# A change to a kernel

A Trainium2 kernel in Tile for eight cores. Each change is traced through the code before it is run; then its result is given, and at the end why.

## The reference

~~~python
import numpy as np
import jax
import jax.numpy as jnp
def _softmax(x, axis=-1):
    return jax.nn.softmax(x, axis=axis)
def _gelu(x):
    return jax.nn.gelu(x, approximate=True)
def _silu(x):
    return jax.nn.silu(x)
def _sigmoid(x):
    return jax.nn.sigmoid(x)
def _layernorm(x, axis=-1, eps=1e-05):
    m = jnp.mean(x, axis=axis, keepdims=True)
    v = jnp.var(x, axis=axis, keepdims=True)
    return (x - m) / jnp.sqrt(v + eps)
def _scatter_add(tgt, idx, src, axis=0):
    return tgt.at[idx].add(src)
def _segment_sum(src, seg, n):
    return jax.ops.segment_sum(src, seg, n)
kernel_name = 'mk_seq_preln_d1_jaxref_r4_0fe826'
def setup_float32(seed: int=0):
    np.random.seed(seed)
    _w = jnp.asarray
    def _L0_attn_setup():
        import jax, jax.numpy as jnp
        import numpy as np
        N_HEADS = 16
        key = jax.random.key(0)
        ks = jax.random.split(key, 6)
        B, C, E = (2, 512, 256)
        s = 1.0 / np.sqrt(E)
        return {'x': jax.random.normal(ks[0], (B, C, E), jnp.float32), 'Wq': jax.random.normal(ks[1], (E, E), jnp.float32) * s, 'Wk': jax.random.normal(ks[2], (E, E), jnp.float32) * s, 'Wv': jax.random.normal(ks[3], (E, E), jnp.float32) * s, 'Wo': jax.random.normal(ks[4], (E, E), jnp.float32) * s, 'bo': jnp.zeros((E,), jnp.float32)}
    _L0_attn_in = _L0_attn_setup()
    def _L0_ffn_setup():
        import jax, jax.numpy as jnp
        import numpy as np
        BLOCK_SIZE = 32
        FP6_E2M3_MAX = 7.5
        def _build_fp6_e2m3_grid():
            vals = set()
            for bits in range(64):
                s = bits >> 5 & 1
                e = bits >> 3 & 3
                m = bits & 7
                v = m / 8.0 if e == 0 else (1.0 + m / 8.0) * 2.0 ** (e - 1)
                vals.add(-v if s else v)
            return np.array(sorted(vals), dtype=np.float32)
        _GRID = jnp.asarray(_build_fp6_e2m3_grid())
        def _nearest_on_grid(x, grid):
            idx = jnp.clip(jnp.searchsorted(grid, x), 0, grid.shape[0] - 1)
            idx_lo = jnp.maximum(idx - 1, 0)
            v_hi = grid[idx]
            v_lo = grid[idx_lo]
            return jnp.where(jnp.abs(x - v_lo) <= jnp.abs(x - v_hi), v_lo, v_hi)
        def _mx_quantize(t, eps=1e-30):
            rows, K = t.shape
            blocks = t.reshape(rows, K // BLOCK_SIZE, BLOCK_SIZE)
            scales = jnp.maximum(jnp.max(jnp.abs(blocks), axis=-1) / FP6_E2M3_MAX, eps)
            q = _nearest_on_grid(blocks / scales[..., None], _GRID)
            return (q, scales)
        key = jax.random.key(0)
        k1, k2, k3 = jax.random.split(key, 3)
        x = jax.random.normal(k1, (8, 2048, 256), dtype=jnp.float32)
        weight = jax.random.normal(k2, (256, 256), dtype=jnp.float32) * 0.02
        bias = jax.random.normal(k3, (256,), dtype=jnp.float32) * 0.02
        return {'x': x, 'weight': weight, 'bias': bias}
    _L0_ffn_in = _L0_ffn_setup()
    _d = {'L0_attn_x': _L0_attn_in['x'], 'L0_attn_Wq': _L0_attn_in['Wq'], 'L0_attn_Wk': _L0_attn_in['Wk'], 'L0_attn_Wv': _L0_attn_in['Wv'], 'L0_attn_Wo': _L0_attn_in['Wo'], 'L0_attn_bo': _L0_attn_in['bo'], 'L0_ffn_weight': _L0_ffn_in['weight'], 'L0_ffn_bias': _L0_ffn_in['bias']}
    _x0 = _d['L0_attn_x']
    _d['L0_attn_x'] = jax.random.normal(jax.random.fold_in(jax.random.key(0), 1), (4, 2048, 256), dtype=_x0.dtype)
    del _x0
    return _d
def reference_float32(L0_attn_x, L0_attn_Wq, L0_attn_Wk, L0_attn_Wv, L0_attn_Wo, L0_attn_bo, L0_ffn_weight, L0_ffn_bias):
    def _L0_attn_ref(x, Wq, Wk, Wv, Wo, bo):
        import jax, jax.numpy as jnp
        import numpy as np
        N_HEADS = 16
        B, C, E = x.shape
        H = N_HEADS
        D = E // H
        q = (x @ Wq).reshape(B, C, H, D).transpose(0, 2, 1, 3)
        k = (x @ Wk).reshape(B, C, H, D).transpose(0, 2, 1, 3)
        v = (x @ Wv).reshape(B, C, H, D).transpose(0, 2, 1, 3)
        scores = jnp.einsum('bhqd,bhkd->bhqk', q, k)
        causal = jnp.tril(jnp.ones((C, C), dtype=bool))
        scores = jnp.where(causal, scores, -jnp.inf)
        attn = jax.nn.softmax(scores / jnp.sqrt(jnp.float32(E)), axis=-1)
        ctx = jnp.einsum('bhqk,bhkd->bhqd', attn, v)
        ctx = ctx.transpose(0, 2, 1, 3).reshape(B, C, E)
        return ctx @ Wo + bo
    def _L0_ffn_ref(x, weight, bias):
        import jax, jax.numpy as jnp
        import numpy as np
        BLOCK_SIZE = 32
        FP6_E2M3_MAX = 7.5
        def _build_fp6_e2m3_grid():
            vals = set()
            for bits in range(64):
                s = bits >> 5 & 1
                e = bits >> 3 & 3
                m = bits & 7
                v = m / 8.0 if e == 0 else (1.0 + m / 8.0) * 2.0 ** (e - 1)
                vals.add(-v if s else v)
            return np.array(sorted(vals), dtype=np.float32)
        _GRID = jnp.asarray(_build_fp6_e2m3_grid())
        def _nearest_on_grid(x, grid):
            idx = jnp.clip(jnp.searchsorted(grid, x), 0, grid.shape[0] - 1)
            idx_lo = jnp.maximum(idx - 1, 0)
            v_hi = grid[idx]
            v_lo = grid[idx_lo]
            return jnp.where(jnp.abs(x - v_lo) <= jnp.abs(x - v_hi), v_lo, v_hi)
        def _mx_quantize(t, eps=1e-30):
            rows, K = t.shape
            blocks = t.reshape(rows, K // BLOCK_SIZE, BLOCK_SIZE)
            scales = jnp.maximum(jnp.max(jnp.abs(blocks), axis=-1) / FP6_E2M3_MAX, eps)
            q = _nearest_on_grid(blocks / scales[..., None], _GRID)
            return (q, scales)
        batch_shape = x.shape[:-1]
        in_features = x.shape[-1]
        x2 = x.astype(jnp.float32).reshape(-1, in_features)
        w2 = weight.astype(jnp.float32)
        xq, xs = _mx_quantize(x2)
        wq, ws = _mx_quantize(w2)
        xd = (xq * xs[..., None]).reshape(x2.shape)
        wd = (wq * ws[..., None]).reshape(w2.shape)
        out = xd @ wd.T + bias
        return out.reshape(*batch_shape, -1)
    x = L0_attn_x
    x = x + _L0_attn_ref(_layernorm(x, axis=-1), L0_attn_Wq, L0_attn_Wk, L0_attn_Wv, L0_attn_Wo, L0_attn_bo)
    x = x + _L0_ffn_ref(_layernorm(x, axis=-1), L0_ffn_weight, L0_ffn_bias)
    return x
_drawn_inputs = setup_float32
def setup_float32(seed=0):
    import zlib
    import numpy as np
    out = dict(_drawn_inputs(seed))
    spreads = {'L0_attn_bo': (0.0, 0.1)}
    factors = {'L0_ffn_bias': 2.938}
    for name, (base, spread) in spreads.items():
        noise = np.random.default_rng([zlib.crc32(name.encode()), seed]).standard_normal(out[name].shape)
        drawn = base * np.exp(spread * noise) if base else spread * noise
        out[name] = jnp.asarray(drawn.astype(out[name].dtype))
    for name, factor in factors.items():
        out[name] = (out[name] * factor).astype(out[name].dtype)
    return out
def setup_inputs():
    return {k: jnp.asarray(v).astype(jnp.bfloat16) for k, v in setup_float32(0).items()}
def reference(**inputs):
    out = reference_float32(**{k: v.astype(jnp.float32) for k, v in inputs.items()})
    return jax.tree.map(lambda v: v.astype(jnp.bfloat16), out)
~~~

## The kernel

This version passes the check below. Parts that the changes do not touch are left out, as marked.

~~~python
from concourse import mybir
import concourse.bass as bass
from concourse.kernels.custom_comms.mesh import tile_mesh_allgather_device
A = mybir.AluOpType
F = mybir.dt.float32
B = mybir.dt.bfloat16
I = mybir.dt.int32
AF = mybir.ActivationFunctionType
X = mybir.AxisListType.X
ET = mybir.EngineType
GROUPS = [list(range(8))]
NT = 16
EPS = 1e-5
VW = 18
CHUNKS = [[0, 1], [2, 3], [4, 5], [6], [7]]
LAG = 3
PE_PART = "pe"
NWARM = 8
SUM_MIN, SUM_MAX = 1e-18, 1e18
def input_shard_spec():
    return {"L0_attn_x": (("core_a", "core_b"), None, None)}
def kernel(tc, ins, outs):
# ... lines 23 to 27 left out
    with (
        tc.sbuf_pool(name="cst", bufs=1) as cp,
        tc.psum_pool(name="ps", bufs=1) as pp,
    ):
        wk = tc.sbuf_pool(name="wk", bufs=2)
# ... lines 33 to 35 left out
        xall = cp.tile([128, NT, 256], B, name="xall")
        xv = x[0].rearrange("(t r) e -> r t e", r=128)
        w = {n: cp.tile([128, 2, 258 if n == "o" else 256], B, name="w" + n) for n in "qkvo"}
        wfs = cp.tile([128, 2, 256], B, name="wfs")
# ... lines 40 to 48 left out
        bo1 = cp.tile([128, 1, 258], B, name="bo1")
        nc.vector.memset(bo1[:], 0.0)
        nc.sync.dma_start(out=bo1[0:1, 0, 0:256], in_=bo[:].rearrange("(o n) -> o n", o=1))
        bf1 = cp.tile([128, 1, 256], B, name="bf1")
        nc.vector.memset(bf1[:], 0.0)
        nc.sync.dma_start(out=bf1[0:1, 0], in_=bf[:].rearrange("(o n) -> o n", o=1))
        par = nc.sync.snap(nc.sync.partition_id() % 2)
        qpar = nc.tensor.snap(nc.tensor.partition_id() % 2)
        mpar = nc.gpsimd.snap(nc.gpsimd.partition_id() % 2)
        xq = cp.tile([128, 8, 256], B, name="xq")
        xqv = x[0].rearrange("(u i h) e -> i h u e", u=8, h=2)
        nc.sync.dma_start(out=xq[:], in_=xqv[:, bass.ds(par, 1), :, :])
        scratch = cp.tile([128, 512], B, name="scratch")
        nc.vector.memset(scratch[:], 0.0)
        ident = cp.tile([128, 128], B, name="ident")
        nc.gpsimd.memset(ident[:], 0.0)
        nc.gpsimd.affine_select(out=ident[:], in_=ident[:], compare_op=A.not_equal, fill=1.0, base=0,
                                pattern=[[-1, 128]], channel_multiplier=1)
        pm = cp.tile([128, 2], F, name="pm")
        it = cp.tile([128, 1], I, name="it")
# ... lines 69 to 72 left out
        epsc = cp.tile([128, 1], F, name="epsc")
        nc.vector.memset(epsc[:], EPS)
        tri = cp.tile([128, 2, 64], B, name="tri")
# ... lines 76 to 78 left out
        mask = cp.tile([128, 64], B, name="mask")
        nc.gpsimd.tensor_copy(mask[:], tri[:, bass.ds(mpar, 1), :].rearrange("p o q -> p (o q)"))
        ones = cp.tile([128, 128], B, name="ones")
        nc.gpsimd.memset(ones[:], 0.0)
        nc.gpsimd.memset(ones[0:1, :], 1.0)
        vaug = cp.tile([128, NT, 16, VW], B, name="vaug")
        nc.gpsimd.memset(vaug[:, 0:4, :, 16:18], 1.0)
        phs = []
        for i in range(6):
            ph = cp.tile([128, 2, 2, 2, 128], B, name=f"ph{i}")
# ... lines 89 to 91 left out
        xnT = cp.tile([128, 2, NT * 128], B, name="xnT")
        kT = cp.tile([128, 2, NT * 128], B, name="kT")
        qT = cp.tile([128, 2, 2, 1024], B, name="qT")
        xT2 = xnT[:].rearrange("p e (i h) -> p e i h", h=2)
        def stats(g):
            st = wp.tile([128, 4, 6], F, name="st")
            mv = wp.tile([128, 4, 2], F, name="mv", bufs=3)
            for i in range(4):
                nc.vector.bn_stats(st[:, i], xall[:, 4 * g + i])
            for i in range(4):
                nc.vector.bn_aggr(mv[:, i], st[:, i])
            return mv
        def normed(g, mv, rs):
            xn = wp.tile([128, 4, 256], B, name="xn")
            for i in range(4):
                nc.vector.tensor_scalar(xn[:, i], xall[:, 4 * g + i], mv[:, i, 0:1], rs[:, i : i + 1],
                                        op0=A.subtract, op1=A.mult)
            return xn
        def transposed(g, xn):
            tp = pp.tile([128, 2, 512], B, name="tp", tag="m", bufs=1)
            for i in range(4):
                for e in range(2):
                    nc.tensor.transpose(tp[:, e, 128 * i : 128 * i + 128],
                                        xn[:, i, 128 * e : 128 * e + 128], ident[:])
            return tp
        def k_mm(g, m, ps):
            cs = slice(512 * g, 512 * g + 512)
            for e in range(2):
                nc.tensor.matmul(ps, lhsT=w["k"][:, e, 128 * m : 128 * m + 128], rhs=xnT[:, e, cs],
                                 start=e == 0, stop=e == 1)
        def q_mm(g, m, ps):
            for e in range(2):
                nc.tensor.matmul(ps, lhsT=w["q"][:, e, 128 * m : 128 * m + 128],
                                 rhs=xT2[:, e, 256 * g : 256 * g + 256, bass.ds(qpar, 1)], start=e == 0, stop=e == 1)
        def q_evac(g, hp, ms, ps):
            nc.vector.tensor_scalar(qT[:, hp, ms, 256 * g : 256 * g + 256], ps, pm[:, hp : hp + 1], None, op0=A.mult)
        def v_mm(g, t2, ps):
            for i in range(2):
                t = 4 * g + 2 * t2 + i
                for e in range(2):
                    nc.tensor.matmul(ps[:, i], lhsT=xnT[:, e, 128 * t : 128 * t + 128], rhs=w["v"][:, e],
                                     start=e == 0, stop=e == 1)
        def v_evac(g, t2, ps):
            t = 4 * g + 2 * t2
            nc.vector.tensor_copy(vaug[:, t : t + 2, :, 0:16], ps.rearrange("p t (h d) -> p t h d", d=16))
        def first_stage():
            cs = slice(0, 512)
            warm = pp.tile([128, 512], F, name="warm", tag="s", bufs=3)
            for i in range(NWARM):
                nc.tensor.matmul(warm[:], lhsT=scratch[:, 0:128], rhs=scratch[:], start=True, stop=True)
            st = wp.tile([128, 4, 6], F, name="st")
            mv = wp.tile([128, 4, 2], F, name="mv", bufs=3)
            rss = [wp.tile([128, 2], F, name=f"rs0_{j}") for j in range(2)]
            def root(j):
                for i in (2 * j, 2 * j + 1):
                    nc.vector.bn_aggr(mv[:, i], st[:, i])
                nc.scalar.activation(rss[j][:], mv[:, 2 * j : 2 * j + 2, 1], AF.Sqrt, bias=epsc[:])
            xns = [wp.tile([128, 256], B, name=f"xn0_{i}", bufs=1) for i in range(4)]
            def norm(i):
                nc.vector.tensor_scalar(xns[i][:], xall[:, i], mv[:, i, 0:1], rss[i // 2][:, i % 2 : i % 2 + 1],
                                        op0=A.subtract, op1=A.mult)
# ... lines 153 to 159 left out
            dummy = wp.tile([128, 1], F, name="dummy")
# ... lines 161 to 166 left out
            tps = [pp.tile([128, 512], B, name="tp0", tag=t, bufs=1) for t in ("m", "ctx")]
            for i in range(4):
                for e in range(2):
                    nc.tensor.transpose(tps[e][:, 128 * i : 128 * i + 128], xns[i][:, 128 * e : 128 * e + 128], ident[:])
            nc.vector.tensor_copy(xnT[:, 0, cs], tps[0][:])
            nc.scalar.copy(xnT[:, 1, cs], tps[1][:])
            psk = pp.tile([128, 512], F, name="psk0", tag="s", bufs=3)
            k_mm(0, 0, psk[:])
            nc.scalar.copy(kT[:, 0, cs], psk[:])
            psq = pp.tile([128, 256], F, name="psq0", tag="s", bufs=3)
            q_mm(0, 0, psq[:])
            st = wp.tile([128, 4, 6], F, name="st")
            mv1 = wp.tile([128, 4, 2], F, name="mv", bufs=3)
# ... lines 180 to 188 left out
        def second_stage(mv):
            psk = pp.tile([128, 512], F, name="psk1", tag="m", bufs=1)
            k_mm(0, 1, psk[:])
            psq = pp.tile([128, 256], F, name="psq1", tag="ctx", bufs=1)
            q_mm(0, 1, psq[:])
            vh, t = newton_start(mv[:, :, 1], 4)
            rs = wp.tile([128, 4], F, name="rs")
# ... lines 196 to 200 left out
            psv = [pp.tile([128, 2, 256], F, name="psv0", tag=t, bufs=1) for t in ("m", "ctx")]
# ... lines 202 to 208 left out
        def newton_start(var, n):
            vh = wp.tile([128, n], F, name=f"rs_v{n}")
            nc.vector.tensor_scalar(vh[:], var, 1.0, EPS, op0=A.mult, op1=A.add)
            t = wp.tile([128, n], I, name=f"rs_t{n}")
            nc.vector.tensor_single_scalar(t[:], vh[:].bitcast(I), 1, op=A.logical_shift_right)
            nc.vector.tensor_scalar(t[:], t[:], -1.0, 1597463007.0, op0=A.mult, op1=A.add)
            return vh, t
        def newton_end(y, vh, t, n):
            cur = t[:].bitcast(F)
            for i in range(2):
                a = wp.tile([128, n], F, name=f"rs_a{n}")
                nc.gpsimd.tensor_tensor(a[:], cur, cur, op=A.mult)
                nc.gpsimd.tensor_tensor(a[:], a[:], vh[:], op=A.mult)
                nc.gpsimd.tensor_scalar(a[:], a[:], -0.5, 1.5, op0=A.mult, op1=A.add)
                nc.gpsimd.tensor_tensor(y, cur, a[:], op=A.mult)
                cur = y
        def stage_in(g):
            st = wp.tile([128, 4, 6], F, name="st")
            mv = wp.tile([128, 4, 2], F, name="mv", bufs=3)
# ... lines 228 to 233 left out
            rs = wp.tile([128, 4], F, name="rs")
# ... lines 235 to 240 left out
        def project_in(g, xn):
# ... lines 242 to 246 left out
            psq = pp.tile([128, 2, 256], F, name="psq", tag="m", bufs=1)
# ... lines 248 to 250 left out
            qr = wp.tile([128, 2, 256], B, name="qr")
            nc.vector.tensor_copy(qr[:], psq[:])
            for hp in range(2):
                (nc.vector if g == 1 else nc.gpsimd).tensor_scalar(
                    qT[:, hp, :, 256 * g : 256 * g + 256], qr[:], pm[:, hp : hp + 1], 0.0, op0=A.mult, op1=A.add)
            scored.add(("q", g))
            for m in range(2):
                yield PE_PART
                ps = pp.tile([128, 512], F, name="psk", tag="m", bufs=1)
# ... lines 260 to 263 left out
            for t2 in range(2):
                yield PE_PART
                ps = pp.tile([128, 2, 256], F, name="psv", tag="m", bufs=1)
# ... lines 267 to 273 left out
        def pool_done(ns):
            pool_free[0] = max(pool_free[0], clock[0]) + ns
            return pool_free[0] - clock[0] + 800
        def blocks(v):
            return v.rearrange("p (b k) -> p b k", k=32)
        def scales(v, n, tag):
            bm = wp.tile([128, 8 * n], F, name=f"{tag}bm{n}")
            nc.vector.tensor_reduce(bm[:], blocks(v), axis=X, op=A.max, apply_absolute_value=True)
            return bm
        def quantize(eng, v, n, bm, rs, rs75, xd, tag):
            for _ in quantized(eng, v, n, bm, rs, rs75, xd, tag):
                pass
        def quantized(eng, v, n, bm, rs, rs75, xd, tag):
            sc = wp.tile([128, 8 * n], F, name=f"{tag}sc{n}")
            ri = wp.tile([128, 8 * n], F, name=f"{tag}ri{n}")
            if rs is None:
                nc.vector.tensor_scalar(sc[:], bm[:], 1.0 / 7.5, 1e-30, op0=A.mult, op1=A.max)
                nc.vector.reciprocal(ri[:], sc[:])
            else:
                for i in range(n):
                    cs = slice(8 * i, 8 * i + 8)
# ... lines 295 to 299 left out
            t = wp.tile([128, 256 * n], F, name=f"{tag}t{n}")
# ... lines 301 to 303 left out
            c = wp.tile([128, 256 * n], F, name=f"{tag}c{n}")
            nc.vector.tensor_single_scalar(c[:].bitcast(I), t[:].bitcast(I), 0x7F800000, op=A.bitwise_and)
            nc.vector.tensor_scalar(c[:], c[:], 1.0, 1.5 * 2.0**20, op0=A.max, op1=A.mult)
            u = wp.tile([128, 256 * n], F, name=f"{tag}u{n}")
# ... lines 308 to 311 left out
        wdT = cp.tile([128, 2, 256], B, name="wdT")
        def stage_w():
            wv = wp.tile([128, 512], F, name="wv")
            nc.gpsimd.tensor_copy(wv[:], wfs[:].rearrange("p m n -> p (m n)"))
            yield pool_done(1500), False, False, 2800, 0
            wd = wp.tile([128, 512], B, name="wd")
# ... lines 318 to 320 left out
            tp = pp.tile([128, 2, 2, 128], B, name="tpw", tag="m", bufs=1)
            for m in range(2):
                for e in range(2):
                    nc.tensor.transpose(tp[:, e, m], wd[:, 256 * m + 128 * e : 256 * m + 128 * e + 128], ident[:])
            yield 0, True, True, 400, 0
            nc.vector.tensor_copy(wdT[:].rearrange("p e (m n) -> p e m n", m=2), tp[:])
            scored.add("wd")
        every = cp.tile([128, 8, 8, 256], B, name="every")
        oh = out.rearrange("n (u i h) e -> u h i n e", u=8, h=2)
        ov = out.rearrange("n (u i h) e -> u i n (h e)", u=8, h=2)
        ctxs = [cp.tile([128, 256], B, name=f"ctxs{i}") for i in range(8)]
        def ctx_T(us, es, cT):
            n = len(us)
            tp = pp.tile([128, len(es), n, 128], B, name=f"tpc{n}", tag="m", bufs=1)
            for j, e in enumerate(es):
                for i, u in enumerate(us):
                    nc.tensor.transpose(tp[:, j, i], ctxs[u][:, 128 * e : 128 * e + 128], ident[:])
            return lambda: nc.vector.tensor_copy(
                cT[:, es[0] : es[-1] + 1].rearrange("p e (n q) -> p e n q", n=n), tp[:])
        def project(ps, i, lhs, wt, bias):
            for e in range(2):
                nc.tensor.matmul(ps[:, i], lhsT=lhs[:, e, 128 * i : 128 * i + 128], rhs=wt[:, e, 0:256],
                                 start=e == 0, stop=False)
            nc.tensor.matmul(ps[:, i], lhsT=ones[:], rhs=bias[:, 0, 0:256], start=False, stop=True)
        def projected(n, lhs, wt, bias, cost):
            yield PE_PART
            ps = pp.tile([128, n, 256], F, name=f"pso{n}", tag="m", bufs=1)
            for i in range(n):
                if i:
                    yield 0, True, True, 0, 640
                    yield PE_PART
                project(ps, i, lhs, wt, bias)
            yield 0, True, True, cost, 0
            return ps
        def post_in(us, ps):
            n = len(us)
            x1 = wp.tile([128, n, 256], F, name=f"x1_{n}", bufs=3)
            nc.vector.tensor_tensor(x1[:], ps[:], xq[:, us[0] : us[-1] + 1], op=A.add)
            st = wp.tile([128, n, 6], F, name=f"st2_{n}")
            mv = wp.tile([128, n, 2], F, name=f"mv2_{n}")
            for i in range(n):
                nc.vector.bn_stats(st[:, i], x1[:, i])
            for i in range(n):
                nc.vector.bn_aggr(mv[:, i], st[:, i])
            return x1, mv
        def centred(x1, mv, n):
            xc = wp.tile([128, 256 * n], F, name=f"xc{n}")
            for i in range(n):
                nc.vector.tensor_scalar(xc[:, 256 * i : 256 * i + 256], x1[:, i], mv[:, i, 0:1], None,
                                        op0=A.subtract)
            return xc, scales(xc[:], n, "qx")
        def post_out(us, xd, x1):
            n = len(us)
            yield PE_PART
            tp = pp.tile([128, 2, n, 128], B, name=f"tpx{n}", tag="m", bufs=1)
            for i in range(n):
                for e in range(2):
                    nc.tensor.transpose(tp[:, e, i], xd[:, 256 * i + 128 * e : 256 * i + 128 * e + 128], ident[:])
            yield 0, True, True, 200 * n, 640
            xT = wp.tile([128, 2, n * 128], B, name=f"xT{n}")
            nc.vector.tensor_copy(xT[:].rearrange("p e (n q) -> p e n q", n=n), tp[:])
            ps = yield from projected(n, xT, wdT, bf1, 400 * n)
            mine = wp.tile([128, n, 256], B, name=f"mine{n}")
            nc.vector.tensor_tensor(mine[:], ps[:], x1[:], op=A.add)
            send(us, mine)
        def send(us, mine):
            for i, u in enumerate(us):
                tile_mesh_allgather_device(tc, every[:, u], mine[:, i], "R p f -> S p R f", replica_groups=GROUPS)
                nc.sync.dma_start(out=ov[u], in_=every[:, u].rearrange("p (n h) e -> p n (h e)", h=2))
        def post(us):
# ... lines 391 to 394 left out
            cT = wp.tile([128, 2, n * 128], B, name=f"cT{n}")
# ... lines 396 to 400 left out
            rs = wp.tile([128, 2, n], F, name=f"rs2_{n}")
# ... lines 402 to 406 left out
            xc, bm = centred(x1, mv, n)
            yield 600 + pool_done(2400) - (800 if n == 1 else 1800), False, False, 600 + 500 * n, 0
            xd = wp.tile([128, 256 * n], B, name=f"xd{n}")
            parts = quantized(nc.vector, xc[:], n, bm, rs[:, 0], rs[:, 1], xd[:], "qx")
# ... lines 411 to 418 left out
        cT_tail = cp.tile([128, 2, 128], B, name="cT_tail")
        xqa = cp.tile([128, 1, 258], B, name="xqa")
        def stage_m():
            nc.gpsimd.tensor_copy(xqa[:, 0, 0:256], xq[:, 7])
            for i, (t, p, n) in enumerate(((w["o"], 128, 2), (bo1, 1, 1), (xqa, 128, 1))):
                sm = wp.tile([p, n], F, name=f"mean_s{i}")
                t = t[0:p]
                nc.vector.tensor_reduce(sm[:], t[:, :, 0:256], axis=X, op=A.add)
                nc.gpsimd.tensor_scalar(sm[:], sm[:], -1.0 / 256, 0.0, op0=A.mult, op1=A.add)
                nc.gpsimd.tensor_copy(t[:, :, 256], sm[:])
                hi = wp.tile([p, n], F, name=f"mean_h{i}")
                nc.gpsimd.tensor_copy(hi[:], t[:, :, 256])
                nc.gpsimd.tensor_tensor(t[:, :, 257], sm[:], hi[:], op=A.subtract)
                yield pool_done(1200), False, False, 800, 0
        def tail_mm(px, lhsT, rhs, last=False):
            nc.tensor.matmul(px[:, 0:257], lhsT=lhsT, rhs=rhs[:, 0:257], start=False, stop=False,
                             skip_group_check=True)
            nc.tensor.matmul(px[:, 256:257], lhsT=lhsT, rhs=rhs[:, 257:258], start=False, stop=last,
                             skip_group_check=True)
        def tail_a(us):
            yield PE_PART
            copy = ctx_T(us, (0,), cT_tail)
            yield 0, True, True, 200, 0
            copy()
            yield 0, False, False, 0, 900
            yield PE_PART
            px = ctx_of["px"]
            tail_mm(px, ident[:], xqa[:, 0])
            tail_mm(px, ones[:], bo1[:, 0])
            tail_mm(px, cT_tail[:, 0], w["o"][:, 0])
        def tail_b(us):
            dummy = wp.tile([128, 1], F, name="dummy")
            nc.scalar.activation(dummy[:], epsc[:], AF.Sqrt)
            ctx_T(us, (1,), cT_tail)()
            px = ctx_of["px"]
            tail_mm(px, cT_tail[:, 1], w["o"][:, 1], last=True)
            nm = wp.tile([128, 1], F, name="nm")
            last_ok()
            xc = wp.tile([128, 256], F, name="xc1")
            nc.vector.tensor_copy(nm[:], px[:, 256:257])
            nc.vector.tensor_scalar(xc[:], px[:, 0:256], px[:, 256:257], None, op0=A.add)
            sq = wp.tile([128, 256], F, name="sq")
            sd = wp.tile([128, 3], F, name="sd")
            nc.scalar.activation(sq[:], px[:, 0:256], AF.Square, bias=nm[:], accum_out=sd[:, 0:1])
            nc.scalar.activation(sd[:, 1:2], sd[:, 0:1], AF.Sqrt, bias=epsc[:], scale=1.0 / 256)
            x1 = wp.tile([128, 1, 256], F, name="x1_1", bufs=3)
            nc.scalar.copy(x1[:, 0], px[:, 0:256])
            bm = scales(xc[:], 1, "qx")
            nc.vector.tensor_single_scalar(bm[:], bm[:], 1.0 / 7.5, op=A.mult)
            sc = wp.tile([128, 8], F, name="qxsc1")
            nc.vector.scalar_tensor_tensor(sc[:], in0=sd[:, 1:2].broadcast_to([128, 8]), scalar=1e-30, in1=bm[:],
                                           op0=A.mult, op1=A.max)
            ri = wp.tile([128, 8], F, name="qxri1")
            nc.vector.reciprocal(ri[:], sc[:])
            t = wp.tile([128, 256], F, name="qxt1")
            nc.vector.tensor_tensor(blocks(t[:]), blocks(xc[:]), ri[:].unsqueeze(2).broadcast_to([128, 8, 32]),
                                    op=A.mult)
            rs = wp.tile([128, 1], F, name="rs_tail")
            nc.vector.reciprocal(rs[:], sd[:, 1:2])
            c = wp.tile([128, 256], F, name="qxc1")
            nc.vector.tensor_single_scalar(c[:].bitcast(I), t[:].bitcast(I), 0x7F800000, op=A.bitwise_and)
            nc.vector.tensor_scalar(sc[:], sc[:], rs[:], None, op0=A.mult)
            nc.vector.tensor_scalar(c[:], c[:], 1.0, 1.5 * 2.0**20, op0=A.max, op1=A.mult)
            u = wp.tile([128, 256], F, name="qxu1")
            xd = wp.tile([128, 256], B, name="xd1")
            ps = pp.tile([128, 256], F, name="psf_tail", tag="m", bufs=1)
            sides = (slice(0, 128), slice(128, 256))
            for cs in sides:
                nc.tensor.matmul(ps[:, cs], lhsT=ones[:], rhs=bf1[:, 0, cs], start=True, stop=False,
                                 skip_group_check=True)
            xT = wp.tile([128, 2, 128], B, name="xT1")
            parts = ((nc.vector, 0, 8),)
            for op in (A.add, A.subtract):
                for eng, b0, b1 in parts:
                    cs = slice(32 * b0, 32 * b1)
                    eng.tensor_tensor(u[:, cs], (t if op == A.add else u)[:, cs], c[:, cs], op=op)
            for eng, b0, b1 in ((nc.vector, 0, 4), (nc.vector, 4, 8)):
                cs = slice(32 * b0, 32 * b1)
                eng.tensor_tensor(blocks(xd[:, cs]), blocks(u[:, cs]),
                                  sc[:, b0:b1].unsqueeze(2).broadcast_to([128, b1 - b0, 32]), op=A.mult)
            count_ok()
            for e in range(2):
                tp = pp.tile([128, 128], B, name="tpx_tail", tag="s", bufs=3)
                nc.tensor.transpose(tp[:], xd[:, 128 * e : 128 * e + 128], ident[:])
                (nc.scalar.copy if e == 0 else nc.vector.tensor_copy)(xT[:, e], tp[:])
            mine = wp.tile([128, 1, 256], B, name="mine1")
            for e, cs in ((0, sides[0]), (0, sides[1]), (1, sides[0]), (1, sides[1])):
                nc.tensor.matmul(ps[:, cs], lhsT=xT[:, e], rhs=wdT[:, e, cs], start=False, stop=e == 1,
                                 skip_group_check=True)
            for cs in sides:
                nc.vector.tensor_tensor(mine[:, 0, cs], ps[:, cs], x1[:, 0, cs], op=A.add)
            halves = [slice(0, 64), slice(64, 128)]
            with tc.collective(replica_groups=GROUPS, shared_outs=[every[rows, 7] for rows in halves], sems=2) as cc:
                for rows, sem in zip(halves, cc.sems):
                    cc.remote_dma_broadcast_einops(every[rows, 7], mine[rows, 0], remote_sem=sem,
                                                   repeat="R p f -> S p R f")
                for rows, sem in zip(halves, cc.sems):
                    cc.wait_inc(sem, 16, acquire=[every[rows, 7]])
            for rows, eng in zip(halves, (nc.sync, nc.sync)):
                eng.dma_start(out=ov[7, rows], in_=every[rows, 7].rearrange("p (n h) e -> p n (h e)", h=2))
            yield 0, True, False, 0, 0
        rounds = []
        for c, qts in enumerate(CHUNKS):
            nq = len(qts)
            for m in range(2):
                hc = 128 * nq
                pieces = [("half", hc)]
                for hp in range(2):
                    full = []
                    for t in range(2 * qts[-1] + 1):
                        f = min(q for q in qts if 2 * q >= t)
                        full.append(("full", 128 * (qts[-1] + 1 - f), hp, t, f))
                    pieces += sorted(full, key=lambda s: -s[1] if c < len(CHUNKS) - 1 else -s[3])
                if c < len(CHUNKS) - 1 and (c or m == 0):
                    pieces = pieces[1:] + pieces[:1]
                cur = []
                n0 = len(rounds)
                for p in pieces + [None]:
                    if p is None or sum(q[1] for q in cur) + p[1] > 512:
                        rounds.append(dict(c=c, m=m, qts=qts, pieces=cur, cols=sum(q[1] for q in cur)))
                        cur = []
                    cur.append(p)
                rounds[n0]["first"] = True
                rounds[-1]["last"] = True
        phc = [0]
        def emit_S(rd):
            m, qts = rd["m"], rd["qts"]
            rd["S"] = [pp.tile([128, 2, 512], F, name="S", tag="s", bufs=3) for _ in range(2)]
            mm, col = [], 0
            for p in rd["pieces"]:
                if p[0] == "half":
                    for hp in range(2):
                        for q in qts:
                            mm.append((hp, 2 * q + 1, col, 128 * q + 64, 64))
                            col += 64
                else:
                    _, n, hp, t, f = p
                    mm.append((hp, t, col, 128 * f, n))
                    col += n
            for hp, t, col, q0, n, s in [p + (s,) for p in mm for s in range(4)]:
                nc.tensor.matmul(
                    rd["S"][s // 2][:, s % 2, col : col + n],
                    lhsT=kT[32 * s : 32 * s + 32, m, 128 * t : 128 * t + 128],
                    rhs=qT[32 * s : 32 * s + 32, hp, m, q0 : q0 + n],
                    start=True, stop=True, skip_group_check=True)
        def runs(rd):
            out, col = [], 0
            for p in rd["pieces"]:
                if p[0] == "half" or not out or out[-1][0] == "half":
                    out.append([p[0], col, 0])
                out[-1][2] += p[1]
                col += p[1]
            return out
        def emit_exp(rd):
            nq = len(rd["qts"])
            rd["P"], rd["H"] = [], []
            for pr in range(2):
                S = rd["S"][pr]
                rd["P"].append(wp.tile([128, 2, 512], B, name="P", bufs=10))
                for kind, c0, n in runs(rd):
                    if kind == "half":
                        rd["H"].append(phs[phc[0] % len(phs)])
                        phc[0] += 1
                        nc.scalar.activation(
                            rd["H"][pr][:, :, :, 0:nq, 64:128],
                            S[:, :, c0 : c0 + n].rearrange("p s (h q k) -> p s h q k", h=2, q=nq),
                            AF.Exp, scale=1.0 / 16.0)
                    else:
                        nc.scalar.activation(rd["P"][pr][:, :, c0 : c0 + n], S[:, :, c0 : c0 + n],
                                             AF.Exp, scale=1.0 / 16.0)
        def emit_masks(rd):
            eng = nc.vector if rd["c"] else nc.gpsimd
            nq = len(rd["qts"])
            for pr in range(2):
                col = 0
                for p in rd["pieces"]:
                    if p[0] == "half":
                        for s in range(2):
                            pv = rd["H"][pr][:, s, :, 0:nq, 64:128]
                            eng.tensor_tensor(
                                pv, pv, mask[:].unsqueeze(1).unsqueeze(1).broadcast_to([128, 2, nq, 64]), op=A.mult)
                    elif p[3] == 2 * p[4]:
                        pv = rd["P"][pr][:, :, col : col + 64]
                        nc.vector.tensor_tensor(pv, pv, mask[:].unsqueeze(1).broadcast_to([128, 2, 64]), op=A.mult)
                    col += p[1]
        ctx_of = {}
        def emit_PV(rd):
            c, m, qts = rd["c"], rd["m"], rd["qts"]
            nq = len(qts)
            first, last = rd.get("first", False), rd.get("last", False)
            if first:
                tail = c == len(CHUNKS) - 1 and m == 1
                t = pp.tile([128, 136 * nq + (258 if tail else 0)], F, name="ctx", tag="ctx", bufs=1)
                ctx_of[0] = t[:, 0 : 136 * nq].rearrange("p (n h d) -> p n h d", h=8, d=17)
                if tail:
                    ctx_of["px"] = t[:, 136 * nq :]
            ctx = ctx_of[0]
            todo = []
            for s in range(4):
                col = 0
                for p in rd["pieces"]:
                    if p[0] == "half":
                        for hp in range(2):
                            for i, q in enumerate(qts):
                                todo.append((i, 2 * s + hp, 2 * q + 1, rd["H"][s // 2][:, s % 2, hp, i, :]))
                    else:
                        for k in range(p[1] // 128):
                            lhsT = rd["P"][s // 2][:, s % 2, col + 128 * k : col + 128 * k + 128]
                            todo.append((p[4] - qts[0] + k, 2 * s + p[2], p[3], lhsT))
                    col += p[1]
            for i, hh, t, lhsT in todo:
                nc.tensor.matmul(ctx[:, i, hh, :], lhsT=lhsT, rhs=vaug[:, t, 8 * m + hh, 0:17],
                                 start=first, stop=last, skip_group_check=True)
                first = False
            if last:
                ri = ris[:, qts[0] : qts[-1] + 1, m]
                nc.vector.reciprocal(ri, ctx[:, :, :, 16])
                for i, q in enumerate(qts):
                    nc.vector.tensor_tensor(
                        ctxs[q][:, 128 * m : 128 * m + 128].rearrange("p (h d) -> p h d", d=16), ctx[:, i, :, 0:16],
                        ri[:, i].unsqueeze(2).broadcast_to([128, 8, 16]), op=A.mult)
                if c == len(CHUNKS) - 1:
                    if m == 0:
                        bg.append(Bg(early_ok()))
                    bg.append(Bg((tail_b if m else tail_a)(qts)))
                elif m == 1:
                    bg.append(Bg(post(qts)))
        ris = cp.tile([128, 8, 2, 8], F, name="ris")
        okp = cp.tile([128, 2], F, name="okp")
        okb = cp.tile([128, 16], B, name="okb")
        ok_all = cp.tile([128, 8, 16], B, name="ok_all")
        ok_sum = cp.tile([1, 1], I, name="ok_sum")
        ones_c = cp.tile([128, 1], B, name="ones_c")
        def sums_ok(eng, ri, out, n):
            ge = wp.tile([128, n], F, name=f"ok_ge{n}")
            eng.tensor_single_scalar(ge[:], ri, SUM_MIN, op=A.is_ge)
            le = wp.tile([128, n], F, name=f"ok_le{n}")
            eng.tensor_single_scalar(le[:], ri, SUM_MAX, op=A.is_le)
            eng.tensor_tensor(ge[:], ge[:], le[:], op=A.mult)
            nc.vector.tensor_reduce(out, ge[:], axis=X, op=A.min)
        def early_ok():
            nc.gpsimd.memset(ones_c[:], 1.0)
            sums_ok(nc.gpsimd, ris[:].rearrange("p u m h -> p (u m h)")[:, 0:120], okp[:, 0:1], 120)
            yield 0, False, False, 0, 0
        def last_ok():
            sums_ok(nc.gpsimd, ris[:, 7, 1, :], okp[:, 1:2], 8)
            nc.gpsimd.tensor_tensor(okb[:], okp[:, 0:1].broadcast_to([128, 16]), okp[:, 1:2].broadcast_to([128, 16]),
                                    op=A.mult)
            tile_mesh_allgather_device(tc, ok_all[:], okb[:], "R p f -> S p R f", replica_groups=GROUPS)
        def count_ok():
            ps = pp.tile([1, 8], F, name="ps_ok", tag="s", bufs=3)
            nc.tensor.matmul(ps[:], lhsT=ones_c[:], rhs=ok_all[:, :, 0], start=True, stop=True)
            sm = wp.tile([1, 1], F, name="ok_s")
            nc.vector.tensor_reduce(sm[:], ps[:], axis=X, op=A.add)
            nc.vector.tensor_copy(ok_sum[:], sm[:])
        def shifted():
            nonlocal wp
            with tc.sbuf_pool(name="slow", bufs=1) as sp:
                wp = sp
                kall = sp.tile([128, 2049], I, name="kall")
                nc.gpsimd.iota(kall[:], pattern=[[1, 2049]], base=-1, channel_multiplier=0)
                kp = sp.tile([128, 2048], F, name="kp")
                nc.gpsimd.tensor_copy(kp[:], kall[:, bass.ds(1 - mpar, 2048)])
                tok_i = sp.tile([128, 1], I, name="tok_i")
                nc.gpsimd.iota(tok_i[:], pattern=[[0, 1]], base=0, channel_multiplier=2)
                tok = sp.tile([128, 1], F, name="tok")
                nc.vector.tensor_copy(tok[:], tok_i[:])
                mines = sp.tile([128, 8, 256], B, name="mines")
                with tc.For_i(0, 8) as u:
                    hide = sp.tile([128, 2048], F, name="hide")
                    nc.vector.tensor_scalar(hide[:], kp[:], tok[:], -1e30, op0=A.is_gt, op1=A.mult)
                    cs = sp.tile([128, 256], B, name="slow_ctx")
                    with tc.For_i(0, 4) as hm:
                        qs = sp.tile([128, 1, 128], B, name="slow_q")
                        m, hp = hm % 2, hm // 2
                        nc.vector.tensor_copy(qs[:], qT[:].rearrange("p a b n -> p (a b) n")[:, bass.ds(hm, 1),
                                                                                            bass.ds(u * 128, 128)])
                        ks = sp.tile([128, 1, 2048], B, name="slow_k")
                        nc.vector.tensor_copy(ks[:], kT[:, bass.ds(hm % 2, 1), :])
                        for sl in range(4):
                            rows = slice(32 * sl, 32 * sl + 32)
                            S = sp.tile([128, 2048], F, name="slow_S", bufs=2)
                            for j in range(2):
                                ps = pp.tile([128, 1024], F, name="slow_ps", tag="s", bufs=3)
                                for k in range(2):
                                    c0 = 1024 * j + 512 * k
                                    nc.tensor.matmul(ps[:, 512 * k : 512 * k + 512],
                                                     lhsT=qs[rows, 0, :],
                                                     rhs=ks[rows, 0, c0 : c0 + 512], start=True, stop=True)
                                nc.vector.tensor_tensor(S[:, 1024 * j : 1024 * j + 1024], ps[:],
                                                        hide[:, 1024 * j : 1024 * j + 1024], op=A.add)
                            mx = sp.tile([128, 1], F, name="slow_mx")
                            nc.vector.tensor_reduce(mx[:], S[:], axis=X, op=A.max)
                            nc.vector.tensor_single_scalar(mx[:], mx[:], -1.0 / 16.0, op=A.mult)
                            P = sp.tile([128, 2048], B, name="slow_P", bufs=2)
                            nc.scalar.activation(P[:], S[:], AF.Exp, bias=mx[:], scale=1.0 / 16.0)
                            tp = pp.tile([128, 2048], B, name="slow_tp", tag="s", bufs=3)
                            for t in range(NT):
                                nc.tensor.transpose(tp[:, 128 * t : 128 * t + 128], P[:, 128 * t : 128 * t + 128],
                                                    ident[:])
                            PT = sp.tile([128, 2048], B, name="slow_PT", bufs=2)
                            nc.vector.tensor_copy(PT[:], tp[:])
                            ctx = pp.tile([128, 17], F, name="slow_pv", tag="ctx", bufs=1)
                            for t in range(NT):
                                nc.tensor.matmul(ctx[:], lhsT=PT[:, 128 * t : 128 * t + 128], rhs=vaug[:, t, bass.ds(8 * m + 2 * sl + hp, 1), 0:17],
                                                 start=t == 0, stop=t == NT - 1)
                            ri = sp.tile([128, 1], F, name="slow_ri")
                            nc.vector.reciprocal(ri[:], ctx[:, 16:17])
                            nc.vector.tensor_scalar(cs[:, bass.ds(128 * m + 32 * sl + 16 * hp, 16)], ctx[:, 0:16], ri[:], None, op0=A.mult)
                    nc.vector.tensor_single_scalar(tok[:], tok[:], 256.0, op=A.add)
                    def turned(v, name):
                        tp = pp.tile([128, 2, 128], B, name=name + "p", tag="m", bufs=1)
                        for e in range(2):
                            nc.tensor.transpose(tp[:, e], v[:, 128 * e : 128 * e + 128], ident[:])
                        r = sp.tile([128, 2, 128], B, name=name)
                        nc.vector.tensor_copy(r[:], tp[:])
                        return r
                    cT = turned(cs, "slow_cT")
                    ps = pp.tile([128, 1, 256], F, name="slow_po", tag="m", bufs=1)
                    project(ps, 0, cT, w["o"], bo1)
                    x1 = sp.tile([128, 1, 256], F, name="slow_x1")
                    nc.vector.tensor_tensor(x1[:], ps[:], xq[:, bass.ds(u, 1), :], op=A.add)
                    st = sp.tile([128, 6], F, name="slow_st")
                    mv = sp.tile([128, 1, 2], F, name="slow_mv")
                    nc.vector.bn_stats(st[:], x1[:, 0])
                    nc.vector.bn_aggr(mv[:, 0], st[:])
                    rs = sp.tile([128, 2], F, name="slow_rs")
                    vh, tt = newton_start(mv[:, :, 1], 1)
                    newton_end(rs[:, 0:1], vh, tt, 1)
                    nc.vector.tensor_single_scalar(rs[:, 1:2], rs[:, 0:1], 1.0 / 7.5, op=A.mult)
                    xc, bm = centred(x1, mv, 1)
                    xd = sp.tile([128, 256], B, name="slow_xd")
                    quantize(nc.vector, xc[:], 1, bm, rs[:, 0:1], rs[:, 1:2], xd[:], "qx")
                    xT = turned(xd, "slow_xT")
                    ps = pp.tile([128, 1, 256], F, name="slow_po", tag="m", bufs=1)
                    project(ps, 0, xT, wdT, bf1)
                    nc.vector.tensor_tensor(mines[:, bass.ds(u, 1), :], ps[:], x1[:], op=A.add)
                ev = every[:].rearrange("p u r f -> p (u r f)").rearrange("p (r u f) -> p r u f", r=8, u=8)
                tile_mesh_allgather_device(tc, ev.rearrange("p r u f -> p r (u f)"),
                                           mines[:].rearrange("p u f -> p (u f)"), "R p f -> S p R f",
                                           replica_groups=GROUPS)
                for u in range(8):
                    for h in range(2):
                        nc.sync.dma_start(out=oh[u, h],
                                          in_=ev[:, :, u].rearrange("p (n h) f -> p n h f", h=2)[:, :, h, :])
        class Bg:
            def __init__(self, gen):
                self.gen, self.ready, self.bank, self.cost, self.pe, self.half = gen, 0, True, 400, 400, False
        bg = []
        holder = [None]
        def begin(item):
            try:
                got = next(item.gen)
            except StopIteration:
                got = None
                bg.remove(item)
            item.half = got == PE_PART
            if item.half:
                holder[0] = item
            elif got is None:
                holder[0] = None if holder[0] is item else holder[0]
            else:
                delay, item.bank, hold, item.cost, item.pe = got
                item.ready = clock[0] + delay
                holder[0] = item if hold else (None if holder[0] is item else holder[0])
        def step(item):
            begin(item)
            if item.half:
                begin(item)
        credit = [0.0, 0.0]
        def begin_bg(near):
            done, halves = [], []
            while min(credit) > 0:
                for item in sorted(bg, key=lambda i: not i.bank):
                    if (item.ready <= clock[0] and (holder[0] in (None, item) or not item.bank)
                            and item not in done and (item.cost < 1800 or not near)):
                        done.append(item)
                        credit[0] -= item.cost
# ... lines 797 to 800 left out
                        break
                else:
                    break
            return halves
# ... lines 805 to 810 left out
        def finish_holder(but):
            while holder[0] not in (None, but):
                step(holder[0])
        def last_stage(rd):
            return max(max(rd["qts"]) // 2 if p[0] == "half" else p[3] // 4 for p in rd["pieces"])
        def require(what):
            item = stages.get(what[1])
            if what not in scored:
                for i in bg:
                    if i.half:
                        begin(i)
                finish_holder(item)
                while what not in scored:
                    step(item)
        def pv(rd):
            require(("v", last_stage(rd)))
            emit_PV(rd)
        for r, rd in enumerate(rounds):
# ... lines 829 to 838 left out
            if r == 2:
                stages[1] = Bg(second)
                bg.append(stages[1])
            if rd["c"] == 0 and r >= 3:
                begin(stages[1])
                halves = [stages[1]] if stages[1].half else []
            elif rd["c"]:
                for i, n in enumerate((1500 if rd["c"] < 3 else 2000, 800)):
                    credit[i] = min(credit[i] + n * rd["cols"] / 512, n)
                halves = begin_bg(any(q.get("last") for q in rounds[max(r - LAG, 0) : r - LAG + 2]))
# ... lines 849 to 871 left out
~~~

## The check

Each version is built for the chip and then run in the instruction-level simulator with its race detector on. The run must end, and the outputs must be finite and agree with the reference within bounds. A version can fail by a data race, a semaphore race, a deadlock, NaN or inf, wrong values, a read of memory that it has not written, or a refusal by the build. The simulator fills memory that was never written with NaN and refuses most reads of bytes that still belong to an earlier tile. Tile gives a tile its slot at its first write; tiles of one tag take their slots in the order in which the code first writes them, while other ready work may be reordered; a deadlock over slots is found when the kernel is built. The race detector takes semaphore waits and drains, with what follows from them, as order. Queue order serves between TensorE's matmuls and transposes, except in the row-tile case below; on another engine it does not order a compute instruction's write after an earlier compute instruction's read, whatever the distance. It also counts as data races, when nothing orders them, two engines on one PSUM bank and 32-partition quadrant, reads included; two matmuls from different row tiles of one tiling mode into one bank and quadrant; and two Pool instructions in which different Q7 cores both read or both write the same 16 partitions, the cores being counted from each operand's start partition. A wait on an engine's compute instruction covers its earlier compute instructions. Most reads of SBUF or PSUM bytes last written under another tensor's name are refused, padding included.

## Change 1, to the kernel above

~~~diff
--- before.py
+++ after.py
@@ -608,11 +608,16 @@
             first, last = rd.get("first", False), rd.get("last", False)
             if first:
                 tail = c == len(CHUNKS) - 1 and m == 1
-                t = pp.tile([128, 136 * nq + (258 if tail else 0)], F, name="ctx", tag="ctx", bufs=1)
+                t = pp.tile([128, 512], F, name="ctx", tag="ctx", bufs=1)
+                ctx_of["warm"] = t[:, 272:512]
                 ctx_of[0] = t[:, 0 : 136 * nq].rearrange("p (n h d) -> p n h d", h=8, d=17)
                 if tail:
-                    ctx_of["px"] = t[:, 136 * nq :]
+                    ctx_of["px"] = t[:, 136 * nq : 136 * nq + 258]
             ctx = ctx_of[0]
+            if c == 0 and m == 0:
+                for _ in range(4):
+                    nc.tensor.matmul(ctx_of["warm"], lhsT=scratch[:, 0:128], rhs=scratch[:, 0:240], start=True,
+                                     stop=True, skip_group_check=True)
             todo = []
             for s in range(4):
                 col = 0
~~~

### Trace

1. The diff, in order.
 - The `ctx` tile becomes `[128, 512]` F for every chunk; tag "ctx", bufs=1.
 - `ctx_of["warm"]` names columns 272:512 of it.
 - `ctx_of["px"]` gains an explicit end, 136*nq+258.
 - Under `if c == 0 and m == 0`, four matmuls of `scratch` go into the warm columns with `start=True`. The test sits outside `if first`.

2. Space. 512 fp32 are 2048 bytes, one PSUM bank. Tag "ctx" already holds `psv` at `[128, 2, 256]` F, also 2048 bytes. Tag "s" takes 3 × 2 banks for `S`, "m" one, "ctx" one: 8 of 8, as before. This closes.

3. Slices. With nq=2 the accumulators fill columns 0:272, and warm starts at 272. In the tail nq=1, so px is 136:394, width 258; `tail_mm` uses columns 0:257 of it. Warm overlaps px only in name, because the warm matmuls run only for c=0. This closes.

4. Operands. `scratch` is bf16 `[128, 512]`, zeroed by `nc.vector.memset(scratch[:], 0.0)` before any use; lhsT is 128 columns, rhs is 240, output 240 fp32 inside one bank. The shapes are legal. No line reads the warm columns. Both writers of the bank are TensorE and use K=128, so no different row tiles meet there.

5. How often do the warm matmuls run? `emit_PV` is called once per round. For c=0, m=0, qts=[0,1]: the half piece is 128 columns. Per hp, t=0 gives f=0 and 256 columns, t=1 gives f=1 and 128, t=2 gives 128, so 512 per hp. The rotation puts the half last. Rounds: round 0 = hp 0 full pieces (512), round 1 = hp 1 full pieces (512), round 2 = half (128, `last`). The warm block therefore runs three times, not once.

6. What does `start=True` do besides writing its 240 columns? The Trainium skill's page PSUM — Partial Sum Buffer states that a first matmul clears the has_written bits of the whole 2 KiB bank on the quadrants it writes, data kept, and that a later matmul without the flag overwrites where the bit is clear. The warm output covers all 128 partitions, so all four quadrants.

7. Round 0: warm clears, then the first PV matmul has `start=first` true and clears again. The hp 0 accumulators (hh = 0, 2, 4, 6) gather t=0 for both q, then t=1, 2 for q=1. Harmless here.

8. Round 1: warm clears the bits again. `first` is False, and hh = 1, 3, 5, 7 are written for the first time in the group, so overwriting is right there. The hh-even sums stay as data with clear bits.

9. Round 2: warm clears everything once more. The todo list is one matmul per (i, hh): `(i, 2 * s + hp, 2 * q + 1, ...)`, all with `start=False`. Every accumulator has a clear bit, so each is overwritten. The contributions of t = 0..2q are lost; only key tile 2q+1 remains. `skip_group_check=True` is set on both kinds of matmul, and the skill says the chip raises no error.

10. What remains in the sums? `emit_exp` writes only columns 64:128 of the half tile, while lhsT is `rd["H"][...][:, s % 2, hp, i, :]`, all 128 columns. The fill of columns 0:64 is in left-out lines. Tile 2q+1 holds keys later than all of the first 64 queries of block q, so a correct causal result requires zeros there. On partitions 0–63 the denominator column 16 is then exactly 0.

11. `nc.vector.reciprocal(ri, ctx[:, :, :, 16])` meets 0 and yields inf in `ris`; the following multiply forms 0 × inf = NaN in `ctxs[0]` and `ctxs[1]`, columns 0:128. These enter `post`, through the transposes and `project`.

12. Does the guard mend it? `sums_ok` compares `ris` with SUM_MAX=1e18, so inf gives 0 and `count_ok` counts short; `shifted()` could recompute the output from `qT`, `kT` and `vaug`. Its call is in unprinted lines. Even then, inf and NaN have already passed through the fast path, including `mine`, `every` and the first stores to `out`.

13. Rounds of c=0, m=1 and later chunks contain no warm matmul, and each group's first matmul has its own start. They stay sound.

14. Weighing: the bank clear in rounds 1 and 2 is certain and destroys the accumulation of chunk 0, m=0. The first symptom is a reciprocal of zero, ahead of any comparison of finite values. A pass would need the fallback to run and intermediate non-finite values to be tolerated. The forecast is inf, then NaN, on the way.

Verdict before the run: it produces NaN or inf (chance of passing: 9 in 100).

### Result

The version produced NaN or inf.

~~~text
concourse.bass_interp.WorkerFailure: Worker process crashed during simulation: 1 (exit code 1), 2 (exit code 1), 3 (exit code 1), 4 (exit code 1), 5 (exit code 1), 6 (exit code 1), 7 (exit code 1), 8 (exit code 1)
Worker 1 raised bass_rust.NonfiniteError: ris_187 has 8192 nonfinite elements, 50%
(The other workers' errors are in this exception's `raised`, and on stderr.)
~~~

## Trying a fix

Steps 6, 9 and 11 found it: `start=True` in rounds 1 and 2 clears the shared bank's bits. `ris_187` is the reciprocal's output; 50% fits partitions 0 to 63 of 128. The message does not say what its 8192 is counted over. Later rounds need warm matmuls that clear nothing.

~~~diff
--- before.py
+++ after.py
@@ -617,5 +617,5 @@
             if c == 0 and m == 0:
                 for _ in range(4):
-                    nc.tensor.matmul(ctx_of["warm"], lhsT=scratch[:, 0:128], rhs=scratch[:, 0:240], start=True,
+                    nc.tensor.matmul(ctx_of["warm"], lhsT=scratch[:, 0:128], rhs=scratch[:, 0:240], start=first,
                                      stop=True, skip_group_check=True)
             todo = []
~~~

Clears now happen only in round 0, before any sum exists. In rounds 1 and 2 the warm matmuls meet clear bits and overwrite, or add zeros to zeros, in columns 272:512. All 12 warm matmuls stay, the tile still fills one bank, and `px` keeps 258 columns. The remaining risk is the simulator's treatment of mixed start and stop flags in one tile; a pass is likely. Chance of passing: 92 in 100.

The patched version passed the check.

The run confirms that the sums survive once the warm matmuls of rounds 1 and 2 clear no bits; the patched version was not run on a chip. It cures the fault, adds no order and keeps all 12 warm matmuls. It does not confirm the reading of 50% as partitions 0 to 63, which rests on the left-out fill of columns 0:64 of the half tiles.

## Why change 1 failed

The deciding rule is on the Trainium skill's PSUM page: a `start=True` matmul clears the has_written bits of its whole bank on the quadrants it writes, not only of its own columns. Before the change, each group's first PV matmul was the one `start=True` matmul in its `ctx` tile.

By the skill page the fast sums would be lost on silicon too, but `sums_ok` rejects inf above `SUM_MAX`, and `shifted()` recomputes from `qT`, `kT` and `vaug`, which are untouched; its call is left out. If that call is made when the count falls short, a chip would still end with the right output; the printed lines do not show it.

The trace in hindsight. The forecast of the trace was right. Steps 6 to 11 decided it, with the count of three rounds in step 5.

Step 5 is false in "the half piece is 128 columns" and "round 2 = half (128, `last`)": `hc = 128 * nq` with nq=2 is 256. The packing into 512, 512 and 256 still gives three rounds.

Step 10 rested on the left-out fill of columns 0:64 of the half tiles; nonfinite `ris` at 50% supports zeros there. Step 12 left the call of `shifted()` open, and neither run settles it: the failing one stopped at `ris` first, and the patched version keeps the sums whole.

To carry over. When dummy matmuls with `start=True` are put in the bank of an accumulator, check that none of them runs between that group's first and last matmul on a quadrant that the group writes, even with disjoint columns and `skip_group_check=True`.
